# A change to a kernel

A Trainium2 kernel in raw Bass. Each change is traced through the code before it is run; then its result is given, and at the end why.

## The inputs

From the reference program:

~~~python
kernel_name = 'mk_seq_preln_d1_jaxref_r4_102af7'
~~~

The reference program's inputs, by name, type and shape:

~~~text
L0_attn_x: float32 [8, 512, 256]
L0_attn_qkv_w: float32 [768, 256]
L0_attn_out_w: float32 [256, 256]
L0_ffn_w1_w: float32 [1024, 256]
L0_ffn_w1_s: float32 [1024]
L0_ffn_w2_w: float32 [1024, 256]
L0_ffn_w2_s: float32 [1024]
L0_ffn_h1_w: float32 [1024, 1024]
L0_ffn_h1_s: float32 [1024]
L0_ffn_h2_w: float32 [1024, 1024]
L0_ffn_h2_s: float32 [1024]
L0_ffn_w3_w: float32 [256, 1024]
L0_ffn_w3_s: float32 [256]
~~~

## The kernel

This version passes the check below. Parts that the changes do not touch are left out, as marked.

~~~python
import concourse.bass as bass
from concourse import mybir
from contextlib import ExitStack
F32 = mybir.dt.float32
F32R = mybir.dt.float32r
U16 = mybir.dt.uint16
I32 = mybir.dt.int32
ALU = mybir.AluOpType
ACT = mybir.ActivationFunctionType
AX = mybir.AxisListType
P = 128
NB, SEQ, EMB = 8, 512, 256
HEADS, HD = 16, 16
HID = 1024
NT = SEQ // P
NF = EMB // P
NH = HID // P
HPT = P // HD
NGLOB = 4
SCALE = HD ** -0.5
LN_EPS = 1e-5
FAR_OFF = 3.0e38
UH = 4
UNITS = NT * HEADS // UH
GROUPS = HEADS // UH
LATER = UNITS - GROUPS
FAR = UNITS - 2 * GROUPS
KEYS = 2 * P
COLS = KEYS + NGLOB
SM_RING = 3
STAT_RING = 4
PARTS = 4
PAIRS = HEADS // 2
SPLIT_SCALE = (-SCALE, 1.0)
Q_PARTS, K_PARTS = (0, 0, 1, 1), (2, 3, 2, 3)
SAVES = PARTS
# ... lines 37 to 40 left out
HALF = SEQ // 2
STEPS = UNITS + NT
SLOTS, SLOT = NH, HID
H1_AT, H2_AT, DN_AT, UP_AT = 0, NH, 2 * NH, 2 * NH + 2
CHUNKS = UP_AT + 4
# ... lines 46 to 58 stand in the diff
        engine.wait_ge(semaphore, value)
def layer_kernel(nc, x, qkvT, outT, ffn_w, ffn_s, s3row, rope, mask, small, out):
# ... lines 61 to 65 left out
    W_UP, W_H1 = 0, 2 * NF * HID
    W_H2 = W_H1 + NH * HID
    W_DN = W_H2 + NH * HID
    def chunk_of_weights(n):
        if n < DN_AT:
            layer, m = divmod(n, NH)
            at = (W_H1, W_H2)[layer]
            return ffn_w[:, at:at + NH * HID].rearrange("p (k o) -> p k o", o=HID)[:, :, m * P:(m + 1) * P]
        if n < UP_AT:
            at = W_DN + (n - DN_AT) * SLOT
            return ffn_w[:, at:at + SLOT].rearrange("p (k o) -> p k o", o=P)
        m = 2 * (n - UP_AT)
        return ffn_w[:, W_UP:W_H1].rearrange("p (u o) -> p u o", o=HID)[:, :, m * P:(m + 2) * P]
    ctx = ExitStack()
    with ctx:
        def sem(name):
            return ctx.enter_context(nc.semaphore(name))
        base = (nc.sbuf_base + 31) // 32 * 32
        arena_bytes = (nc.sbuf_usable_end - base) // 32 * 32 - 64
        ctx.enter_context(nc.sbuf_tensor("arena", [P, arena_bytes // 4], F32))
        used = [base]
        def sb(name, shape, dt=F32, at=None):
            size = 4
            for n in shape[1:]:
                size *= n
            if at is None:
                at = used[0]
                used[0] = (at + size + 31) // 32 * 32
                assert used[0] <= base + arena_bytes, (name, used[0] - base, arena_bytes)
            return nc.alloc_sbuf_tensor_at(name, shape, dt, offset=at)
        W = sb("W", [P, SLOTS, SLOT], F32R)
# ... lines 97 to 99 left out
        b_at = used[0]
# ... lines 101 to 103 left out
        a_act = sb("a_act", [P, NH, SEQ], at=a_at + NH * SEQ * 4)
        b_sum = sb("b_sum", [P, NH, SEQ], at=b_at)
        b_act = sb("b_act", [P, NH, SEQ], at=b_at + NH * SEQ * 4)
        x2_hi = sb("x2_hi", [P, NF, SEQ], F32R, at=b_at)
# ... lines 108 to 117 stand in the diff
        rot = sb("rot", [P, 2, SEQ], at=x_at)
        x1 = sb("x1", [P, NT, EMB])
        y_at = used[0]
        y_acc = sb("y_acc", [P, NT, EMB])
# ... lines 122 to 124 left out
        xnT = sb("xnT", [P, NF, SEQ])
        q = sb("q", [P, NF, SEQ])
        k_at = used[0]
        k = sb("k", [P, NF, SEQ])
        xn2 = sb("xn2", [P, NT, EMB], at=k_at)
# ... lines 130 to 135 stand in the diff
        xnG = sb("xnG", [P, NF, HEADS, NGLOB])
# ... lines 137 to 152 left out
        ve2 = sb("ve2", [P, NT])
# ... lines 154 to 160 stand in the diff
        s3 = sb("s3", [P, EMB])
        cos_sin = sb("cos_sin", [P, 2, SEQ])
        msk = sb("msk", [P, 2, KEYS])
        consts = sb("consts", [P, small.shape[1]])
        vg_mask = sb("vg_mask", [HEADS * NGLOB, HEADS])
        at = 0
# ... lines 167 to 170 left out
        minus_half = consts[:, at:at + 1]
        at += 1
        assert at + UH * NGLOB + 4 * UH == small.shape[1]
        def unit_scores(n, lo=0, hi=KEYS):
            return Sm[:, n % SM_RING, :, lo:hi]
        bank = [ctx.enter_context(nc.psum_tensor(f"bank{i}", [P, 512], F32)) for i in range(8)]
# ... lines 177 to 190 stand in the diff
        x1_loaded = sem("x1_loaded")
        y_copied = sem("y_copied")
        y_stored = sem("y_stored")
        split_saved = [[sem(f"split_saved{f}{kind}") for kind in "qk"] for f in range(NF)]
# ... lines 195 to 197 left out
        low_added = sem("low_added")
        low_summed = sem("low_summed")
        low_found = sem("low_found")
        low_ready = sem("low_ready")
# ... lines 202 to 221 left out
        v_done = sem("v_done")
        v_kept = sem("v_kept")
# ... lines 224 to 263 left out
        down_done = sem("down_done")
# ... lines 265 to 271 stand in the diff
            return r + 2 < NB
# ... lines 273 to 276 left out
        def _(sp):
            def save_split(b, f, kind):
                sp.wait_ge(split_done, 2 * NF * b + 2 * f + kind + 1)
                if b >= 2:
                    if kind:
                        sp.wait_ge(k_stacked[f], 16 * (b - 1))
                    else:
                        sp.wait_ge(q_stacked[f], 32 * NT * (b - 1))
# ... lines 285 to 291 stand in the diff
                used = UNITS * b + GROUPS * (t - 1) + GROUPS // NF * (f + 1)
                wait(sp, s_done, 2 * used)
                pairs = slice(f * PAIRS // NF, (f + 1) * PAIRS // NF)
                for half in range(2):
                    rows = slice(half * PARTS * HD, (half + 1) * PARTS * HD)
                    sp.dma_start(Qs[rows, pairs, half, :].bitcast(F32),
                                 qk_scratch[b % 2][f][0].rearrange("s p c -> p s c")[rows, :, t * P:(t + 1) * P])\
                        .then_inc(q_stacked[f], 16)
            def load_keys(b, f):
                sp.wait_ge(split_saved[f][1], 16 * SAVES * (b + 1))
                wait(sp, s_done, HALVES * b)
                sp.dma_start(Ks[:, f * PAIRS // NF:(f + 1) * PAIRS // NF, :].bitcast(F32),
                             qk_scratch[b % 2][f][1].rearrange("s p c -> p s c")).then_inc(k_stacked[f], 16)
            def load_first_stacks(b):
                for f in range(NF):
                    load_queries(b, 0, f)
                    load_keys(b, f)
            def save_weights(n):
                src = chunk_of_weights(n)
                sp.dma_start(w_scratch[:, n * SLOT:(n + 1) * SLOT].rearrange("p (k o) -> p k o", o=src.shape[2]), src)\
                    .then_inc(scratch_written[n], 16)
            def load_weights(n, slot):
# ... lines 314 to 329 stand in the diff
            def load_x1(b):
# ... lines 331 to 338 left out
            def copy_x1(b):
                if b:
                    sp.wait_ge(y_stored, 16 * NT * b)
                else:
                    sp.wait_ge(low_summed, CHECKS + 1)
                sp.wait_ge(x1_added, NT * (b + 1))
# ... lines 345 to 350 stand in the diff
                    if r >= 0:
                        sp.wait_ge(deep_done, deep + n + 1)
                        if n < NH:
                            load_weights(H2_AT + n, n)
                        elif n - NH in DN_SLOTS:
                            load_weights(DN_AT + n - NH, n - NH)
                        elif r + 1 < NB:
                            if n - NH in UP_SLOTS:
# ... lines 359 to 394 stand in the diff
            for n in OTHERS[4:]:
                save_weights(n)
# ... lines 397 to 412 left out
        def _(pe):
            def misc_free(r, name):
                if r == -2:
# ... lines 416 to 422 stand in the diff
                    else:
                        before = (r - 1, "n3") if r >= 0 else (-2, "vg")
# ... lines 425 to 432 left out
                wait(pe, done, count)
            def ln1_transposes(r, half):
                b = r + 2
                misc_free(r, f"t{half}")
                for t in (2 * half, 2 * half + 1):
                    pe.wait_ge(xn1_done, NT * b + t + 1)
                    for f in range(NF):
                        mm = nc.tensor.transpose(MISC[:, f * 2 * P + t % 2 * P:f * 2 * P + (t % 2 + 1) * P],
                                                 x_in[:, t, f * P:(f + 1) * P], ident)
                mm.then_inc(ln1_turned, 1)
            def qk_projection(r, n):
                b, f, kind = r + 2, n // 2, n % 2
                if b:
                    misc_free(r, f"qk{n}")
                if n == 0:
                    pe.wait_ge(xnT_done, NF * (b + 1))
                col = kind * EMB + f * P
                for kk in range(NF):
                    mm = nc.tensor.matmul(qk_bank(b, n)[:, :], qkv_w[:, kk, col:col + P], xnT[:, kk, :],
                                          start=(kk == 0), stop=(kk == NF - 1))
                mm.then_inc(qk_done, 1)
            def global_scores(r):
# ... lines 455 to 457 left out
                for i in range(2):
                    for f in range(NF):
                        col = (i * NF + f) * HPT * NGLOB
# ... lines 461 to 475 stand in the diff
                b = r + 2
                misc_free(r, "vg")
                pe.wait_ge(xg_done, b + 1)
                for kk in range(NF):
                    mm = nc.tensor.matmul(MISC[0:HEADS * NGLOB, 0:EMB],
                                          xnG[:, kk, :, :].rearrange("p h j -> p (h j)"),
                                          qkv_w[:, kk, 2 * EMB:3 * EMB], start=(kk == 0), stop=(kk == NF - 1))
                mm.then_inc(vg_done, 1)
# ... lines 484 to 527 left out
            def weighted_values(a, n):
# ... lines 529 to 544 left out
                if g == GROUPS - 1:
# ... lines 546 to 552 left out
                    for f in range(NF):
                        mm = nc.tensor.transpose(
# ... lines 555 to 557 left out
            def out_projection(r, i):
# ... lines 559 to 561 left out
                for f in range(NF):
                    mm = nc.tensor.matmul(MISC[:, 0:EMB], featT[:, f, i * P:(i + 1) * P], out_w[:, f, :],
                                          start=(f == 0), stop=(f == NF - 1))
                mm.then_inc(o_done, 1)
            def ln2_transposes(r, i):
# ... lines 567 to 569 left out
                for f in range(NF):
                    mm = nc.tensor.transpose(MISC[:, f * P:(f + 1) * P], xn2[:, i, f * P:(f + 1) * P], ident)
                mm.then_inc(ln2_turned, 1)
            def gated_tile(r, s, general):
                half, m = s // NH, s % NH
                if s < 4:
                    if r:
# ... lines 577 to 582 stand in the diff
                    pe.wait_ge(x2lo_done, NT * r + NT // 2 * (half + 1))
                slot = UP_SLOTS[m // 2]
                if half == 0 and m % 2 == 0:
                    if r:
                        pe.wait_ge(w_loaded[slot], 16 * 3 * r)
                    elif m == 0:
                        pe.wait_ge(w_placed, SLOTS)
                cols = slice(half * HALF, (half + 1) * HALF)
                for u in range(2):
                    for kk in range(NF):
                        col = ((u * NF + kk) * 2 + m % 2) * P
                        lhsT = W[:, slot, col:col + P]
                        for part, h in enumerate((x2_hi, x2_lo)):
# ... lines 596 to 598 left out
                            mm = nc.tensor.matmul(bank[DOWN_BANKS[s % 4]][:, u * HALF:(u + 1) * HALF],
# ... lines 600 to 630 left out
            def down_tile(r, t, general):
# ... lines 632 to 638 left out
                if t == 0:
                    for slot in DN_SLOTS:
                        pe.wait_ge(w_loaded[slot], 16 * (3 * r + 2))
                for kk in range(NH):
                    if t == 0:
                        pe.wait_ge(deep_split, DEEP * r + NH + kk + 1)
                    rhs = W[:, kk // 4, kk % 4 * EMB:(kk % 4 + 1) * EMB]
                    for part, h in enumerate((a_hi, a_lo)):
# ... lines 647 to 649 left out
                        mm = nc.tensor.matmul(bank[DOWN_BANKS[t]][:, 0:EMB], lhsT,
                                              rhs.bitcast(F32) if general else rhs,
# ... lines 652 to 657 stand in the diff
                    scores(a, n)
                if with_f and n < DEEP:
                    deep_quarter(r, n, 0, general)
# ... lines 661 to 674 left out
                if with_f and n < DEEP:
# ... lines 676 to 686 stand in the diff
                        out_projection(r, i)
                    if n == 13:
# ... lines 689 to 699 stand in the diff
            ln1_transposes(-2, 1)
            pe.wait_ge(qkv_loaded, 16)
            for n in range(2 * NF):
                qk_projection(-2, n)
# ... lines 704 to 726 stand in the diff
                act.wait_ge(ln1_turned, NF * (r + 2) + half + 1)
                nc.scalar.copy(xnT[:, :, half * HALF:(half + 1) * HALF],
                               MISC[:, :].rearrange("p (f q) -> p f q", f=NF)).then_inc(xnT_done, 1)
# ... lines 730 to 737 stand in the diff
                if b:
                    act.wait_ge(pv_done, UNITS * b)
                else:
                    act.wait_ge(v_zeroed, 2)
                for t in range(NT):
# ... lines 743 to 749 stand in the diff
                act.wait_ge(s_free, HALVES * a + 2 * n + 2)
# ... lines 751 to 765 left out
            def keep_globals(a, i):
                act.wait_ge(glob_turned, 2 * a + i + 1)
                wait(act, pv_done, UNITS * a + (3 * GROUPS if i else 0))
                nc.scalar.copy(PgT[:, :], MISC[0:HEADS * NGLOB, 0:P]).then_inc(glob_kept, 1)
# ... lines 770 to 775 left out
            def keep_x2hi(a, i):
# ... lines 777 to 785 stand in the diff
                else:
                    act.wait_ge(late_seen, SLOTS - 1)
                    halves = seen[:, :].bitcast(U16)[:, 0:2 * SLOT:2]
                wait(act, low_summed, n)
                nc.scalar.activation(halves if n == CHECKS else junk[:, :], halves, ACT.Copy,
                                     accum_out=low_sum[:, n:n + 1]).then_inc(low_summed, 1)
            def gated(r):
                def up_hi(s):
                    half, m = s // NH, s % NH
                    cols = slice(half * HALF, (half + 1) * HALF)
                    act.wait_ge(mul_done, GATED * r + s + 1)
                    nc.scalar.copy(a_hi[:, m, cols], a_act[:, m, cols]).then_inc(uphi_done, 1)
# ... lines 798 to 807 left out
                up_hi(GATED - 1)
# ... lines 809 to 818 stand in the diff
                        if n == 14:
# ... lines 820 to 832 left out
                    if with_f and n % NH == 6 and n < 2 * NH:
# ... lines 834 to 852 stand in the diff
                gated(r)
                beside_attention(r)
        @block.vector
        def _(dve):
            def ln1_stats(b, t):
                if t == 0:
                    dve.wait_ge(x_loaded, 16 * (b + 1))
# ... lines 860 to 862 left out
            def ln1_apply(b, t):
                dve.wait_ge(rstd1_done, NT * b + t + 1)
                nc.vector.tensor_scalar(x_in[:, t, :], x_in[:, t, :], mv1[:, t, 0:1], rstd1[:, t:t + 1],
                                        ALU.subtract, ALU.mult).then_inc(xn1_done, 1)
            def rotary(b, n):
                dst = (q, k)[n % 2][:, n // 2, :]
                dve.wait_ge(qk_done, 2 * NF * b + n + 1)
                if n >= 2:
                    dve.wait_ge(rope_done, 2 * NF * b + n - 1)
                nc.vector.tensor_tensor(dst, qk_bank(b, n)[:, :], cos_sin[:, 0, :], ALU.mult).then_inc(cos_done, 1)
                nc.vector.stream_shuffle(rot[:, n % 2, :], qk_bank(b, n)[:, :], [p ^ 1 for p in range(32)])\
                    .then_inc(rot_done, 1)
# ... lines 875 to 882 stand in the diff
                nc.vector.tensor_tensor(
                    Kg[:, :, :, :], k[:, :, 0:NGLOB].unsqueeze(2).broadcast_to([P, NF, HPT, NGLOB]),
                    headmask.unsqueeze(1).unsqueeze(3).broadcast_to([P, NF, HPT, NGLOB]), ALU.mult).then_inc(kg_done, 1)
            def keep_global_scores(b):
                dve.wait_ge(g_done, b + 1)
                wait(dve, gs_current, b)
# ... lines 889 to 925 left out
            def inverse_sums(a, i):
                dve.wait_ge(exp_done, UNITS * a + GROUPS * (i + 1))
                wait(dve, rinv_spread, NT * a + i)
                nc.vector.reciprocal(rinv[:, :], rowsum[:, i % 2, :]).then_inc(rinv_done, 1)
# ... lines 930 to 935 stand in the diff
                dve.wait_ge(pv_done, UNITS * a + GROUPS * (i + 1))
                nc.vector.tensor_copy(inv_sum[:, :], bank[7][:, EMB:2 * EMB]).then_inc(inv_done, 1)
# ... lines 938 to 942 left out
            def residual(a, i):
# ... lines 944 to 946 left out
                nc.vector.tensor_tensor(x1[:, i, :], x1[:, i, :], MISC[:, 0:EMB], ALU.add).then_inc(x1_added, 1)
# ... lines 948 to 951 left out
            def ln2_apply(a, i):
                dve.wait_ge(rstd2_done, NT * a + i + 1)
                nc.vector.tensor_scalar(xn2[:, i, :], x1[:, i, :], mv2[:, i, 0:1], rstd2[:, i:i + 1],
                                        ALU.subtract, ALU.mult).then_inc(xn2_done, 1)
# ... lines 956 to 960 left out
            def keep_sum(r, n):
                layer, m = n // NH, n % NH
                dve.wait_ge(deep_done, DEEP * r + n + 1)
                nc.vector.tensor_scalar((b_sum, a_sum)[layer][:, m, :], bank[n % 2][:, :],
                                        scales[:, 2 + layer, m:m + 1], None, ALU.mult).then_inc(sum_kept, 1)
            def finish_y(r, t):
                ps = bank[DOWN_BANKS[t]][:, 0:EMB]
                dve.wait_ge(down_done, NT * r + t + 1)
                nc.vector.tensor_tensor(ps, ps, s3[:, :], ALU.mult).then_inc(down_scaled, 1)
# ... lines 970 to 972 left out
                nc.vector.tensor_tensor(y_acc[:, t, :], y_acc[:, t, :], ps, ALU.add).then_inc(y_done, 1)
# ... lines 974 to 991 stand in the diff
                    if s == 2:
                        ln2_apply(r, NT - 1)
                    dve.wait_ge(silu_done, GATED * r + s + 1)
                    nc.vector.scalar_tensor_tensor(a_act[:, m, half * HALF:(half + 1) * HALF],
                                                   bank[DOWN_BANKS[s % 4]][:, HALF:SEQ], scales[:, 1, m:m + 1],
                                                   silu[:, s % 4, :], ALU.mult, ALU.mult).then_inc(mul_done, 1)
                    if s == 2:
                        keep_x2lo(r, NT - 1)
# ... lines 1000 to 1010 stand in the diff
# ... lines 1011 to 1023 left out
                        if n == UNITS + 1:
                            ln2_apply(a, 2)
                        if n in (UNITS + 2, UNITS + 3):
                            keep_x2lo(a, n - UNITS - 1)
# ... lines 1028 to 1047 stand in the diff
                    finish_y(r, NT - 1)
                if with_q:
# ... lines 1050 to 1058 left out
            for n in range(2 * NF):
                rotary(0, n)
                if n:
                    split_lo(0, n - 1)
            global_keys(0)
            split_lo(0, 2 * NF - 1)
# ... lines 1065 to 1073 stand in the diff
        @block.gpsimd
        def _(pool):
            def rsqrt(b, t, mv, ve, rstd, stats, ve_done, done):
# ... lines 1077 to 1079 left out
                nc.gpsimd.tensor_tensor(rstd[:, t:t + 1], ve[:, t:t + 1], minus_half, ALU.pow).then_inc(done, 1)
# ... lines 1081 to 1088 left out
            def rotary(b, n):
                dst = (q, k)[n % 2][:, n // 2, :]
                pool.wait_ge(rot_done, 2 * NF * b + n + 1)
                nc.gpsimd.tensor_tensor(rot[:, n % 2, :], rot[:, n % 2, :], cos_sin[:, 1, :], ALU.mult)\
                    .then_inc(sin_done, 1)
                pool.wait_ge(sin_done, 2 * NF * b + n + 1)
                pool.wait_ge(cos_done, 2 * NF * b + n + 1)
                nc.gpsimd.tensor_tensor(dst, dst, rot[:, n % 2, :], ALU.add).then_inc(rope_done, 1)
# ... lines 1097 to 1116 left out
            def pack_global(a, n):
                i, g = n // GROUPS, n % GROUPS
                pool.wait_ge(exp_done, UNITS * a + n + 1)
                if g == 0:
                    wait(pool, glob_turned, 2 * (a - 1) + i - 1)
                nc.gpsimd.tensor_copy(Pg[:, i - 2, g // 2, :, g % 2, :], Sm[:, n % SM_RING, :, KEYS:COLS])\
# ... lines 1123 to 1130 stand in the diff
                    pool.wait_ge(kg_done, a + 2)
# ... lines 1132 to 1139 stand in the diff
                for m in range(*GELU_TILES[part]):
                    nc.gpsimd.tensor_tensor(lo[:, m, :], full[:, m, :], hi[:, m, :].bitcast(F32), ALU.subtract)\
                        .then_inc(deep_split, 1)
            def gated(r):
                ln2(r, NT - 1)
                for s in range(GATED):
                    half, m = s // NH, s % NH
                    cols = slice(half * HALF, (half + 1) * HALF)
                    pool.wait_ge(uphi_done, GATED * r + s + 1)
                    nc.gpsimd.tensor_tensor(a_lo[:, m, cols], a_act[:, m, cols], a_hi[:, m, cols].bitcast(F32),
                                            ALU.subtract).then_inc(up_split, 1)
# ... lines 1151 to 1156 stand in the diff
                    if with_a:
                        if 2 * GROUPS <= n + 1 < UNITS:
                            place_global(a, n + 1)
                        if (i := tile_at(n, 5)) is not None:
# ... lines 1161 to 1172 stand in the diff
                        deep_lo(r, n // NH, 1)
                    if with_a and 2 * GROUPS <= n - 1 < UNITS:
                        pack_global(a, n - 1)
                    if with_q and n == UNITS:
                        take_global_scores(b)
# ... lines 1178 to 1181 left out
            for half in range(2):
                rows = slice((1 - half) * PARTS * HD, (2 - half) * PARTS * HD)
                wait(pool, q_zeroed, half)
                nc.gpsimd.memset(Qs[rows, :, half, :].bitcast(F32), 0.0).then_inc(q_zeroed, 1)
# ... lines 1186 to 1189 left out
            pool.wait_ge(rope_loaded, 16)
# ... lines 1191 to 1197 stand in the diff
                gated(r)
                beside_attention(r)
# ... lines 1200 to 1208 left out
def masks(np):
    qi, kj = np.arange(P)[:, None], np.arange(P)[None, :]
    before, own = np.where(kj >= qi, 0.0, FAR_OFF), np.where(kj <= qi, 0.0, FAR_OFF)
# ... lines 1212 to 1215 left out
    minus_half = np.full((P, 1), -0.5, np.float32)
    pick = np.zeros((P, UH * NGLOB), np.float32)
    pick[:NGLOB] = np.tile(np.eye(NGLOB, dtype=np.float32), (1, UH))
    vg = np.zeros((P, 2, UH, 2), np.float32)
# ... lines 1220 to 1232 left out
    order = (heads[:, None] * HD + np.arange(HD)[None, :]).reshape(-1)
    qkv = given["L0_attn_qkv_w"]
    qkv = np.concatenate([qkv[:2 * EMB], qkv[2 * EMB:][order]], 0)
    ffn_w = np.concatenate([tiled(given[f"L0_ffn_{n}_w"].T).reshape(P, -1) for n in ("w1", "w2", "h1", "h2", "w3")], 1)
# ... lines 1237 to 1252 left out
~~~

## The check

Each version is built for the chip and then run in the instruction-level simulator with its race detector on. The run must end, and the outputs must be finite and agree with the reference within bounds. A version can fail by a data race, a semaphore race, a deadlock, NaN or inf, wrong values, a read of memory that it has not written, or a refusal by the build. The simulator fills memory that was never written with NaN and refuses most reads of bytes that still belong to an earlier tile. The race detector takes semaphore waits and drains, with what follows from them, as order. Queue order serves between TensorE's matmuls and transposes, except in the row-tile case below; on another engine it does not order a compute instruction's write after an earlier compute instruction's read, whatever the distance. It also counts as data races, when nothing orders them, two engines on one PSUM bank and 32-partition quadrant, reads included; two matmuls from different row tiles of one tiling mode into one bank and quadrant; and two Pool instructions in which different Q7 cores both read or both write the same 16 partitions, the cores being counted from each operand's start partition. A wait on an engine's compute instruction covers its earlier compute instructions. Most reads of SBUF or PSUM bytes last written under another tensor's name are refused, padding included.

## Change 1, to the kernel above

~~~diff
--- before.py
+++ after.py
@@ -46,13 +46,15 @@
 DN_SLOTS, UP_SLOTS = (0, 1), (2, 3, 4, 5)
 FIRST = {0: H1_AT, 1: H1_AT + 1, 2: UP_AT, 3: UP_AT + 1, 4: UP_AT + 2, 5: UP_AT + 3, 6: H1_AT + 6, 7: H1_AT + 7}
 OTHERS = [n for n in range(CHUNKS) if n not in FIRST.values()]
-EARLY = 6
-CHECKS = (SLOTS + EARLY) // 2
+CHECKS = (SLOTS + 6) // 2
+SHIFT, KNOWN = 3, UNITS
 DOWN_BANKS = (2, 3, 0, 1)
 GELU_TILES = ((0, 4), (4, 6), (6, 7), (7, 8))
 BEFORE = ("t0", "t1", "gs", "vg")
 ROUND = ("t0", "t1", "qk0", "qk1", "qk2", "qk3", "o0", "gs", "o1", "pg0", "o2", "n0", "pg1", "n1", "n2", "o3",
          "vg", "n3")
+OPENING = ("t0", "t1", "qk0", "qk1", "o0", "qk2", "qk3", "gs", "o1", "pg0", "o2", "n0", "pg1", "n1", "n2", "o3",
+           "vg", "n3")
 LN1_STEPS, QK_STEP, GS_STEP = (1, 2), 3, 8
 def wait(engine, semaphore, value):
     if value > 0:
@@ -108,10 +110,11 @@
         x2_lo = sb("x2_lo", [P, NF, SEQ], F32R, at=b_at + NF * SEQ * 4)
         silu = sb("silu", [P, 4, HALF], at=b_at + 2 * NF * SEQ * 4)
         stage_a = sb("stage_a", [P, SLOTS, SLOT], at=a_at)
-        stage_b = sb("stage_b", [P, EARLY, SLOT], at=b_at + 2 * NF * SEQ * 4)
+        stage_b = sb("stage_b", [P, 6, SLOT], at=b_at + 2 * NF * SEQ * 4)
         Ks = sb("Ks", [P, PAIRS, SEQ], F32R)
         Qs = sb("Qs", [P, PAIRS, 2, P], F32R)
         Sm = sb("Sm", [P, SM_RING, UH, COLS])
+        pt_at = used[0]
         PT = sb("PT", [P, 2, 2, UH, P])
         x_at = used[0]
         x_in = sb("x_in", [P, NT, EMB])
@@ -130,6 +133,7 @@
         v_even = sb("v_even", [P, NT, EMB])
         v_odd = sb("v_odd", [P, NT, EMB])
         split = sb("split", [P, 4, SEQ], F32R)
+        split_first = sb("split_first", [P, 4, SEQ], F32R, at=pt_at)
         inv_sum = sb("inv_sum", [P, EMB])
         rinv_wide = sb("rinv_wide", [P, HEADS, HD])
         Vg = sb("Vg", [HEADS * NGLOB, EMB])
@@ -154,7 +158,7 @@
         rstd2 = sb("rstd2", [P, NT])
         low_sum = sb("low_sum", [P, CHECKS + 1])
         low_all = sb("low_all", [P, 1])
-        low_int = sb("low_int", [1, 1], I32)
+        exact_int = sb("exact_int", [1, 1], I32)
         qkv_w = sb("qkv_w", [P, NF, 3 * EMB])
         out_w = sb("out_w", [P, NF, EMB])
         scales = sb("scales", [P, 4, NH])
@@ -177,14 +181,23 @@
         MISC = bank[6]
         def qk_bank(b, n):
             return MISC if b else bank[n]
+        def v_bank(b, t):
+            if b == 1:
+                return bank[t // 2][:, t % 2 * EMB:(t % 2 + 1) * EMB]
+            return bank[4 + t % 2][:, 0:EMB]
+        def parts_of(b, f):
+            return split_first if (b, f) == (0, 1) else split
         consts_loaded = sem("consts_loaded")
         qkv_loaded = sem("qkv_loaded")
         rope_loaded = sem("rope_loaded")
+        msk_loaded = sem("msk_loaded")
         attn_loaded = sem("attn_loaded")
         scratch_written = [sem(f"scratch_written{n}") for n in range(CHUNKS)]
         w_loaded = [sem(f"w_loaded{n}") for n in range(SLOTS)]
-        stage_loaded = [sem(f"stage_loaded{n}") for n in range(CHECKS)]
-        late_loaded = [sem(f"late_loaded{n}") for n in range(SLOTS)]
+        h1_staged = [sem(f"h1_staged{n}") for n in range(2)]
+        up_staged = sem("up_staged")
+        dn_staged = sem("dn_staged")
+        h2_staged = [sem(f"h2_staged{n}") for n in range(NH // 2)]
         w_placed = sem("w_placed")
         late_seen = sem("late_seen")
         x_loaded = sem("x_loaded")
@@ -265,7 +278,7 @@
         down_scaled = sem("down_scaled")
         y_done = sem("y_done")
         block = ctx.enter_context(nc.Block())
-        N_CONST = 4
+        N_CONST = 3
         def has_a(r):
             return r + 1 < NB
         def has_q(r):
@@ -285,7 +298,7 @@
                 rows = qk_scratch[b % 2][f][kind].rearrange("s (e a d) c -> a s e d c", e=2, a=PARTS)
                 for part, source in enumerate((Q_PARTS, K_PARTS)[kind]):
                     sp.dma_start(rows[part].rearrange("s e d c -> (s e) d c"),
-                                 split[:, source, :].bitcast(F32)).then_inc(split_saved[f][kind], 16)
+                                 parts_of(b, f)[:, source, :].bitcast(F32)).then_inc(split_saved[f][kind], 16)
             def load_queries(b, t, f):
                 if t == 0:
                     sp.wait_ge(split_saved[f][0], 16 * SAVES * (b + 1))
@@ -314,16 +327,6 @@
                 sp.wait_ge(scratch_written[n], 16)
                 sp.dma_start(W[:, slot, :].bitcast(F32), w_scratch[:, n * SLOT:(n + 1) * SLOT])\
                     .then_inc(w_loaded[slot], 16)
-            def stage_weights(j):
-                src = chunk_of_weights(FIRST[j] if j < SLOTS else OTHERS[j - SLOTS])
-                dst = stage_a[:, j, :] if j < SLOTS else stage_b[:, j - SLOTS, :]
-                sp.dma_start(dst.rearrange("p (k o) -> p k o", o=src.shape[2]), src).then_inc(stage_loaded[j // 2], 16)
-            def stage_late(j):
-                sp.wait_ge(low_summed, j // 2 + 1)
-                sp.wait_ge(w_placed, j + 1)
-                src = chunk_of_weights(OTHERS[EARLY + j])
-                sp.dma_start(stage_a[:, j, :].rearrange("p (k o) -> p k o", o=src.shape[2]), src)\
-                    .then_inc(late_loaded[j], 16)
             def load_x(b):
                 wait(sp, rope_done, 2 * NF * b)
                 sp.dma_start(x_in[:, :, :], x_v[b]).then_inc(x_loaded, 16)
@@ -345,6 +348,7 @@
                 sp.dma_start(y_acc[:, :, :], x1[:, :, :]).then_inc(y_copied, 16)
             def beside_attention(r):
                 deep = max(r, 0) * DEEP
+                shift = 0 if r >= 0 else SHIFT
                 for n in range(UNITS):
                     if has_a(r) and n % 2 and n < LATER:
                         load_queries(r + 1, n // GROUPS + 1, n % GROUPS // 2)
@@ -359,36 +363,39 @@
                                 load_weights(UP_AT + UP_SLOTS.index(n - NH), n - NH)
                             else:
                                 load_weights(H1_AT + n - NH, n - NH)
-                    if r == -1:
-                        if n < SLOTS:
-                            stage_late(n)
-                        elif n < SLOTS + 4:
-                            save_weights(OTHERS[n - SLOTS])
                     if r == 0 and 4 <= n < 4 + SLOTS:
                         save_weights(FIRST[n - 4])
-                    if has_q(r):
+                    if r >= 0 and has_q(r):
                         if n in (4, 5, 6, 7):
                             save_split(r + 2, (n - 4) // 2, n % 2)
                         if n == 8 and r + 3 < NB:
                             load_x(r + 3)
+                    if r == -1:
+                        if n in (9, 11, 12, 13):
+                            save_split(1, n // 12, int(n in (11, 13)))
+                        if n == 12:
+                            load_x(2)
+                        if n >= 14:
+                            save_weights(OTHERS[2 * n - 28])
+                            save_weights(OTHERS[2 * n - 27])
                 if has_q(r):
                     load_first_stacks(r + 2)
             sp.dma_start(x_in[:, :, :], x_v[0]).then_inc(x_loaded, 16)
             sp.dma_start(consts[:, :], small).then_inc(consts_loaded, 16)
             sp.dma_start(qkv_w[:, :, :], qkvT).then_inc(qkv_loaded, 16)
             sp.dma_start(cos_sin[:, :, :], rope).then_inc(rope_loaded, 16)
-            for j in range(SLOTS):
-                stage_weights(j)
-            sp.dma_start(msk[:, :, :], mask).then_inc(attn_loaded, 16)
+            sp.dma_start(msk[:, :, :], mask).then_inc(msk_loaded, 16)
+            for kind in range(2):
+                save_split(0, 0, kind)
+            save_split(0, 1, 0)
+            load_queries(0, 0, 0)
+            load_keys(0, 0)
+            save_split(0, 1, 1)
+            load_queries(0, 0, 1)
+            load_keys(0, 1)
             sp.dma_start(out_w[:, :, :], outT).then_inc(attn_loaded, 16)
             sp.dma_start(scales[:, :, :], ffn_s).then_inc(attn_loaded, 16)
             sp.dma_start(s3[:, :], s3row.broadcast_to([P, EMB])).then_inc(attn_loaded, 16)
-            for j in range(SLOTS, SLOTS + EARLY):
-                stage_weights(j)
-            for f in range(NF):
-                for kind in range(2):
-                    save_split(0, f, kind)
-            load_first_stacks(0)
             load_x(1)
             load_x1(0)
             beside_attention(-1)
@@ -416,7 +423,7 @@
                     order, n = BEFORE, BEFORE.index(name)
                     before = (r, order[n - 1]) if n else None
                 else:
-                    order = [u for u in ROUND if has_q(r) or u[0] in "opn"]
+                    order = [u for u in (ROUND if r >= 0 else OPENING) if has_q(r) or u[0] in "opn"]
                     n = order.index(name)
                     if n:
                         before = (r, order[n - 1])
@@ -461,15 +468,18 @@
                         mm = nc.tensor.matmul(MISC[:, col:col + HPT * NGLOB], q[:, f, (i + 2) * P:(i + 3) * P],
                                               Kg[:, f, :, :].rearrange("p h j -> p (h j)"), start=True, stop=True)
                 mm.then_inc(g_done, 1)
-            def v_projection(r):
+            def v_projection(r, tiles=range(NT)):
                 b = r + 2
-                for t in range(NT):
-                    if t < 2:
+                for t in tiles:
+                    if b == 1:
+                        if t == 0:
+                            pe.wait_ge(low_ready, 1)
+                    elif t < 2:
                         wait(pe, (prev_kept, cur_kept)[t], (LATER, UNITS)[t] * (b - 1))
                     else:
                         pe.wait_ge(v_kept, 2 * NT * b + 2 * (t - 1))
                     for kk in range(NF):
-                        mm = nc.tensor.matmul(bank[4 + t % 2][:, 0:EMB], xnT[:, kk, t * P:(t + 1) * P],
+                        mm = nc.tensor.matmul(v_bank(b, t), xnT[:, kk, t * P:(t + 1) * P],
                                               qkv_w[:, kk, 2 * EMB:3 * EMB], start=(kk == 0), stop=(kk == NF - 1))
                     mm.then_inc(v_done, 1)
             def values_of_first(r):
@@ -577,6 +587,8 @@
                         pe.wait_ge(y_done, NT * (r - 1) + s + 1)
                     elif s == 0:
                         pe.wait_ge(s_free, HALVES)
+                    elif s == 2:
+                        pe.wait_ge(v_kept, 2 * NT * 2)
                 else:
                     pe.wait_ge(mul_done, GATED * r + s - 3)
                 if m == 0:
@@ -652,6 +664,7 @@
                                               start=(kk == 0 and part == 0), stop=(kk == NH - 1 and part == 1))
                 mm.then_inc(down_done, 1)
             def step(r, n, general):
+                nq = n if r >= 0 else n - SHIFT
                 a, with_a, with_q, with_f = r + 1, has_a(r), has_q(r), r >= 0
                 t, u = n - T_LAG, n - PV_LAG
                 if with_a and n < UNITS:
@@ -676,11 +689,11 @@
                     deep_quarter(r, n, 3, general)
                 if with_f and n >= DEEP:
                     down_tile(r, n - DEEP, general)
-                if with_q and n in LN1_STEPS:
-                    ln1_transposes(r, n - LN1_STEPS[0])
-                if with_q and 0 <= n - QK_STEP < 2 * NF:
-                    qk_projection(r, n - QK_STEP)
-                if with_q and n == GS_STEP:
+                if with_q and nq in LN1_STEPS:
+                    ln1_transposes(r, nq - LN1_STEPS[0])
+                if with_q and 0 <= nq - QK_STEP < 2 * NF:
+                    qk_projection(r, nq - QK_STEP)
+                if with_q and nq == GS_STEP:
                     global_scores(r)
                 if with_a:
                     if (i := tile_at(n, 7)) is not None:
@@ -689,11 +702,14 @@
                         turn_globals(r, 0)
                     if n in (UNITS + 1, UNITS + 2):
                         ln2_transposes(r, n - UNITS)
-            def beside_attention(r, general):
-                for n in range(STEPS):
+            def beside_attention(r, general, first=0):
+                for n in range(first, STEPS):
                     step(r, n, general)
+                    if r == -1 and n >= UNITS:
+                        v_projection(r, [n - UNITS])
                 if has_q(r):
-                    v_projection(r)
+                    if r >= 0:
+                        v_projection(r)
                     values_of_first(r)
             pe.wait_ge(consts_loaded, 16)
             ln1_transposes(-2, 0)
@@ -704,23 +720,26 @@
             v_projection(-2)
             global_scores(-2)
             values_of_first(-2)
-            beside_attention(-1, False)
-            pe.wait_ge(low_found, 1)
-            nc.tensor.matmul(bank[0][0:1, 0:1], low_all[:, :], minus_half, start=True, stop=True)\
-                .then_inc(low_added, 1)
+            for n in range(KNOWN):
+                if n == KNOWN - 1:
+                    pe.wait_ge(low_found, 1)
+                    nc.tensor.matmul(bank[0][0:1, 0:1], low_all[:, :], minus_half, start=True, stop=True)\
+                        .then_inc(low_added, 1)
+                step(-1, n, False)
             pe.wait_ge(low_ready, 1)
-            low_bits = pe.value_load(low_int[0:1, 0:1], min_val=0, max_val=1)
+            exact = pe.value_load(exact_int[0:1, 0:1], min_val=0, max_val=1)
             def rounds(general):
+                beside_attention(-1, general, KNOWN)
                 for r in range(NB):
                     for s in range(GATED):
                         if s == 3:
                             ln2_transposes(r - 1, NT - 1)
                         gated_tile(r, s, general)
                     beside_attention(r, general)
-            with pe.If(low_bits):
+            with pe.If(exact):
+                rounds(False)
+            with pe.Else():
                 rounds(True)
-            with pe.Else():
-                rounds(False)
         @block.scalar
         def _(act):
             def keep_xnT(r, half):
@@ -730,8 +749,11 @@
             def split_hi(r, n):
                 b, f, kind = r + 2, n // 2, n % 2
                 act.wait_ge(rope_done, 2 * NF * b + n + 1)
-                wait(act, split_saved[1 - f][kind], 16 * SAVES * (b + f))
-                nc.scalar.activation(split[:, 2 * kind, :], (q, k)[kind][:, f, :], ACT.Copy,
+                if (b, f) == (1, 0):
+                    act.wait_ge(split_saved[0][kind], 16 * SAVES)
+                elif b:
+                    act.wait_ge(split_saved[1 - f][kind], 16 * SAVES * (b + f))
+                nc.scalar.activation(parts_of(b, f)[:, 2 * kind, :], (q, k)[kind][:, f, :], ACT.Copy,
                                      scale=SPLIT_SCALE[kind]).then_inc(qkhi_done, 1)
             def keep_v(r):
                 b = r + 2
@@ -743,7 +765,7 @@
                     act.wait_ge(v_done, NT * b + t + 1)
                     for unit, v in enumerate((v_even, v_odd)):
                         half = lambda tile: tile.rearrange("p (c u d) -> p c u d", u=2, d=HD)[:, :, unit, :]
-                        nc.scalar.copy(half(v[:, t, :]), half(bank[4 + t % 2][:, 0:EMB])).then_inc(v_kept, 1)
+                        nc.scalar.copy(half(v[:, t, :]), half(v_bank(b, t))).then_inc(v_kept, 1)
             def exponentials(a, n):
                 i, g, r = n // GROUPS, n % GROUPS, n % STAT_RING
                 c0, c1 = (0 if i else P), (COLS if i > 1 else KEYS)
@@ -777,9 +799,28 @@
                 act.wait_ge(ln2_turned, NT * a + i + 1)
                 nc.scalar.copy(x2_hi[:, :, i * P:(i + 1) * P],
                                MISC[:, 0:EMB].rearrange("p (f q) -> p f q", f=NF)).then_inc(x2hi_done, 1)
+            def stage_later(n):
+                if n == 0:
+                    act.dma_start(stage_b[:, 0:4, :].rearrange("p s c -> p (s c)"), ffn_w[:, W_UP:W_H1])\
+                        .then_inc(up_staged, 16)
+                if n == 1:
+                    act.dma_start(stage_b[:, 4:6, :].rearrange("p s c -> p (s c)"), ffn_w[:, W_DN:W_DN + 2 * SLOT])\
+                        .then_inc(dn_staged, 16)
+                if 2 <= n < 2 + NH // 2:
+                    j = n - 2
+                    if j == 0:
+                        act.wait_ge(low_summed, SLOTS // 2)
+                        act.wait_ge(w_placed, 4)
+                    act.dma_start(stage_a[:, 2 * j:2 * j + 2, :].rearrange("p s c -> p (s c)"),
+                                  ffn_w[:, W_H2 + 2 * j * SLOT:W_H2 + 2 * (j + 1) * SLOT]).then_inc(h2_staged[j], 16)
             def check_weights(n):
                 if n < CHECKS:
-                    act.wait_ge(stage_loaded[n], 32)
+                    if n % 2 == 0 and n < 4:
+                        act.wait_ge(h1_staged[n // 2], 16)
+                    elif n == 4:
+                        act.wait_ge(up_staged, 16)
+                    elif n == 6:
+                        act.wait_ge(dn_staged, 16)
                     words = stage_a[:, 2 * n:2 * n + 2, :] if n < SLOTS // 2 else stage_b[:, 2 * n - SLOTS:2 * n - SLOTS + 2, :]
                     words = words.rearrange("p s c -> p (s c)").bitcast(U16)
                     halves = words[:, 0:4 * SLOT:2]
@@ -809,10 +850,13 @@
             def beside_attention(r):
                 a, with_a, with_q, with_f = r + 1, has_a(r), has_q(r), r >= 0
                 for n in range(STEPS):
-                    if with_q and n - 1 in LN1_STEPS:
-                        keep_xnT(r, n - 1 - LN1_STEPS[0])
-                    if with_q and 0 <= n - QK_STEP - 2 < 2 * NF:
-                        split_hi(r, n - QK_STEP - 2)
+                    nq = n if r >= 0 else n - SHIFT
+                    if r == -1:
+                        stage_later(n)
+                    if with_q and nq - 1 in LN1_STEPS:
+                        keep_xnT(r, nq - 1 - LN1_STEPS[0])
+                    if with_q and 0 <= nq - QK_STEP - 2 < 2 * NF:
+                        split_hi(r, nq - QK_STEP - 2)
                     if with_f and n in (NH, 2 * NH):
                         gelu(r, n // NH - 1, 3)
                     if with_a:
@@ -834,19 +878,27 @@
                         gelu(r, n // NH, 1)
                     if with_f and n % NH == 7 and n < 2 * NH:
                         gelu(r, n // NH, 2)
-                    if r == -1 and n == UNITS:
+                    if r == -1 and n in (4, 5, 6):
+                        check_weights(n)
+                    if r == -1 and n == 13:
                         check_weights(CHECKS)
                 if with_q:
                     keep_v(r)
+            act.wait_ge(x_loaded, 16)
+            for n in range(2):
+                act.dma_start(stage_a[:, 4 * n:4 * n + 4, :].rearrange("p s c -> p (s c)"),
+                              ffn_w[:, W_H1 + 4 * n * SLOT:W_H1 + 4 * (n + 1) * SLOT]).then_inc(h1_staged[n], 16)
             keep_xnT(-2, 0)
             keep_xnT(-2, 1)
-            for n in range(2 * NF):
-                split_hi(-2, n)
-                if n:
-                    check_weights(n - 1)
+            split_hi(-2, 0)
+            split_hi(-2, 1)
+            check_weights(0)
+            split_hi(-2, 2)
+            check_weights(1)
+            split_hi(-2, 3)
             keep_v(-2)
-            for n in range(2 * NF - 1, CHECKS):
-                check_weights(n)
+            check_weights(2)
+            check_weights(3)
             act.wait_ge(attn_loaded, 16 * N_CONST)
             beside_attention(-1)
             for r in range(NB):
@@ -875,8 +927,8 @@
             def split_lo(b, n):
                 f, kind = n // 2, n % 2
                 dve.wait_ge(qkhi_done, 2 * NF * b + n + 1)
-                nc.vector.scalar_tensor_tensor(split[:, 2 * kind + 1, :], (q, k)[kind][:, f, :], SPLIT_SCALE[kind],
-                                               split[:, 2 * kind, :].bitcast(F32), ALU.mult, ALU.subtract)\
+                nc.vector.scalar_tensor_tensor(parts_of(b, f)[:, 2 * kind + 1, :], (q, k)[kind][:, f, :],
+                                               SPLIT_SCALE[kind], parts_of(b, f)[:, 2 * kind, :].bitcast(F32), ALU.mult, ALU.subtract)\
                     .then_inc(split_done, 1)
             def global_keys(b):
                 dve.wait_ge(rope_done, 2 * NF * (b + 1))
@@ -930,6 +982,9 @@
             def keep_cur(a, n):
                 dve.wait_ge(cur_turned, UNITS * a + n + 1)
                 wait(dve, pv_done, UNITS * a + n - 1)
+                if a == 0 and n == 0:
+                    for kind in range(2):
+                        dve.wait_ge(split_saved[1][kind], 16 * SAVES)
                 nc.vector.tensor_copy(PT[:, n % 2, 1, :, :].rearrange("p c q -> p (c q)"), bank[5][:, :])\
                     .then_inc(cur_kept, 1)
             def keep_heads(a, i):
@@ -974,18 +1029,20 @@
             def look_at_late(j):
                 if j == 1:
                     dve.wait_ge(low_summed, CHECKS)
-                    dve.wait_ge(late_loaded[0], 16)
+                    dve.wait_ge(h2_staged[0], 16)
                 else:
                     dve.wait_ge(late_seen, j - 1)
-                dve.wait_ge(late_loaded[j], 16)
+                    if j % 2 == 0:
+                        dve.wait_ge(h2_staged[j // 2], 16)
                 words = [stage_a[:, i, :].bitcast(I32) for i in (0, j)]
                 nc.vector.tensor_tensor(seen[:, :], words[0] if j == 1 else seen[:, :], words[1], ALU.bitwise_or)\
                     .then_inc(late_seen, 1)
             def low_bits():
                 dve.wait_ge(low_summed, CHECKS + 1)
                 nc.vector.tensor_reduce(low_all[:, :], low_sum[:, :], AX.X, ALU.max).then_inc(low_found, 1)
+            def no_low_bits():
                 dve.wait_ge(low_added, 1)
-                nc.vector.tensor_scalar(low_int[:, :], bank[0][0:1, 0:1], 0.0, None, ALU.is_lt).then_inc(low_ready, 1)
+                nc.vector.tensor_scalar(exact_int[:, :], bank[0][0:1, 0:1], 0.0, None, ALU.is_ge).then_inc(low_ready, 1)
             def gated(r):
                 for s in range(GATED):
                     half, m = s // NH, s % NH
@@ -1000,11 +1057,14 @@
             def beside_attention(r):
                 a, b, with_a, with_q, with_f = r + 1, r + 2, has_a(r), has_q(r), r >= 0
                 for n in range(STEPS):
+                    nq = n if r >= 0 else n - SHIFT
+                    if r == -1 and n == 14:
+                        low_bits()
                     if with_f and 0 <= n - 1 < DEEP:
                         keep_sum(r, n - 1)
-                    if with_q and 0 <= n - QK_STEP - 1 < 2 * NF:
-                        rotary(b, n - QK_STEP - 1)
-                    if with_q and n == GS_STEP + 1:
+                    if with_q and 0 <= nq - QK_STEP - 1 < 2 * NF:
+                        rotary(b, nq - QK_STEP - 1)
+                    if with_q and nq == GS_STEP + 1:
                         keep_global_scores(b)
                     if with_a:
                         if (i := tile_at(n, 7)) is not None:
@@ -1028,20 +1088,22 @@
                     if with_f and 0 <= n - DEEP - 1 < NT:
                         finish_y(r, n - DEEP - 1)
                     if with_q:
-                        if n == 0:
+                        if nq == 0:
                             for t in range(NT):
                                 ln1_stats(b, t)
-                        if n == 1:
+                        if nq == 1:
                             for t in range(NT):
                                 ln1_apply(b, t)
-                        if 0 <= n - QK_STEP - 2 < 2 * NF:
-                            split_lo(b, n - QK_STEP - 2)
-                        if n == GS_STEP:
+                        if 0 <= nq - QK_STEP - 2 < 2 * NF:
+                            split_lo(b, nq - QK_STEP - 2)
+                        if nq == GS_STEP:
                             global_keys(b)
                         if n == UNITS:
                             take_global_min(b)
-                    if r == -1 and 1 <= n - 4 < SLOTS:
-                        look_at_late(n - 4)
+                    if r == -1 and 1 <= n - 5 < SLOTS:
+                        look_at_late(n - 5)
+                    if r == -1 and n == KNOWN - 1:
+                        no_low_bits()
                 if with_a:
                     residual(a, NT - 1)
                 if with_f:
@@ -1065,9 +1127,9 @@
             keep_global_scores(0)
             take_global_min(0)
             keep_vg(0)
+            dve.wait_ge(msk_loaded, 16)
             dve.wait_ge(attn_loaded, 16 * N_CONST)
             beside_attention(-1)
-            low_bits()
             for r in range(NB):
                 gated(r)
                 beside_attention(r)
@@ -1123,8 +1185,7 @@
                     .then_inc(pg_done, 1)
             def ln2(a, i):
                 rsqrt(a, i, mv2, ve2, rstd2, mv2_done, ve2_done, rstd2_done)
-                if i >= NT - 2:
-                    return
+            def ln2_apply(a, i):
                 pool.wait_ge(rstd2_done, NT * a + i + 1)
                 if i == 0 and a + 1 < NB:
                     pool.wait_ge(split_done, 2 * NF * (a + 2))
@@ -1132,8 +1193,15 @@
                 nc.gpsimd.tensor_scalar(xn2[:, i, :], x1[:, i, :], mv2[:, i, 0:1], rstd2[:, i:i + 1],
                                         ALU.subtract, ALU.mult).then_inc(xn2_done, 1)
             def place_weights(slot):
-                pool.wait_ge(stage_loaded[slot // 2], 32)
-                nc.gpsimd.tensor_copy(W[:, slot, :], stage_a[:, slot, :]).then_inc(w_placed, 1)
+                if slot in UP_SLOTS:
+                    pool.wait_ge(up_staged, 16)
+                    j = UP_SLOTS.index(slot)
+                    src = stage_b[:, 0:4, j * 2 * P:(j + 1) * 2 * P]
+                else:
+                    for n in range(2):
+                        pool.wait_ge(h1_staged[n], 16)
+                    src = stage_a[:, :, slot * P:(slot + 1) * P]
+                nc.gpsimd.tensor_copy(W[:, slot, :].rearrange("p (k o) -> p k o", o=src.shape[2]), src).then_inc(w_placed, 1)
             def deep_lo(r, layer, part):
                 hi, lo, full = ((b_hi, b_lo, b_act), (a_hi, a_lo, a_act))[layer]
                 pool.wait_ge(gelu_done, 2 * len(GELU_TILES) * r + len(GELU_TILES) * layer + part + 1)
@@ -1151,6 +1219,9 @@
             def beside_attention(r):
                 a, b, with_a, with_q, with_f = r + 1, r + 2, has_a(r), has_q(r), r >= 0
                 for n in range(STEPS):
+                    nq = n if r >= 0 else n - SHIFT
+                    if r == -1 and n in (4, 5, 6, 7):
+                        place_weights(UP_SLOTS[n - 4])
                     if with_f and n in (NH, 2 * NH):
                         deep_lo(r, n // NH - 1, 2)
                         deep_lo(r, n // NH - 1, 3)
@@ -1161,12 +1232,16 @@
                             spread_rinv(a, i)
                         if n < UNITS + 1 and (i := tile_at(n, 8)) is not None:
                             ln2(a, i)
-                    if with_q and n == 0:
+                            if r >= 0 and i < 2:
+                                ln2_apply(a, i)
+                        if r == -1 and n in (14, 15):
+                            ln2_apply(a, n - 14)
+                    if with_q and nq == 0:
                         ln1(b)
-                    if with_q and n == QK_STEP:
+                    if with_q and nq == QK_STEP:
                         spread_first(b)
-                    if with_q and 0 <= n - QK_STEP - 1 < 2 * NF:
-                        rotary(b, n - QK_STEP - 1)
+                    if with_q and 0 <= nq - QK_STEP - 1 < 2 * NF:
+                        rotary(b, nq - QK_STEP - 1)
                     if with_f and n % NH == 5 and n < 2 * NH:
                         deep_lo(r, n // NH, 0)
                     if with_f and n % NH == 6 and n < 2 * NH:
@@ -1191,7 +1266,8 @@
             for n in range(2 * NF):
                 rotary(0, n)
             for slot in range(SLOTS):
-                place_weights(slot)
+                if slot not in UP_SLOTS:
+                    place_weights(slot)
             take_global_scores(0)
             beside_attention(-1)
             for r in range(NB):
~~~

### Trace

1. The hunks in order.
- Constants: EARLY becomes the literal 6; SHIFT=3, KNOWN=16 and the MISC order OPENING are added.
- Layout: `split_first` is placed at `pt_at`, over PT; `exact_int` replaces `low_int`.
- Helpers: `v_bank` puts batch 1's values into halves of banks 0 and 1; `parts_of` selects `split_first` for (0,1). Staging semaphores are replaced; `msk_loaded` is added; N_CONST is 3.
- SP: staging leaves this queue, and the batch 1 saves move to n=9, 11, 12, 13.
- PE: `v_projection` takes tiles; round -1 is shifted by 3; the low-bit matmul comes before step 15, and steps 16 to 19 move inside the If.
- ACT: it issues the weight DMAs; checks and splits are rearranged.
- DVE: mask wait, PT wait, earlier `low_bits`, new `no_low_bits`.
- Pool: `place_weights` takes strided sources; `ln2_apply` is split out.

2. Weight layout. ACT loads `stage_a[:, 4n:4n+4]` from W_H1 as raw rows k of HID columns. `place_weights(6)` reads `stage_a[:, :, 768:896]`, shape [P,8,128], which is the old `[:, :, m*P:(m+1)*P]` for m=6. UP slot 2 reads `stage_b[:, 0:4, 0:256]`, shape [P,4,256], matching chunk UP_AT. Slots 0, 1, 6, 7 wait on both h1 semaphores; slots 2 to 5 wait on `up_staged`. The values are placed correctly.

3. Checks. H1 has 8 slots, UP 4, DN 2 and H2 8, which is 22 = CHUNKS. `check_weights(0..3)` reads `stage_a`, 4 and 5 read UP, and 6 reads DN after `dn_staged`. Is H2 loaded over `stage_a` too early? `act.wait_ge(low_summed, SLOTS // 2)` and `act.wait_ge(w_placed, 4)` come first. The Pool prologue places exactly 4 slots, so both readers are done. Closed.

4. Late look. DVE runs j=1..7 at n=6..12. j=1 waits for low_summed 7, which ACT's check 6 at the end of its step 6 supplies. ACT's check 7 at n=13 waits for late_seen 7, given at DVE n=12. `low_bits` at DVE n=14 waits for low_summed 8. Each crossing goes from an earlier or equal step to a later point; the printed lines show no cycle.

5. Low-bit flag. PE waits for low_found, writes `bank[0][0:1, 0:1]`, runs step 15, then waits for low_ready. DVE reads it at the end of its step 15. `is_ge` of a sum that is zero gives 1, so `If(exact)` takes `rounds(False)`. The inversion is consistent. Batch 1's first value tile waits `pe.wait_ge(low_ready, 1)`, so the DVE read precedes that write to bank 0.

6. `split_first`. It has 4*512*4 = 8192 bytes, and PT has 2*2*4*128*4 = 8192. SP saves it by `parts_of(0,1)`. DVE's `keep_cur(0,0)` waits for both split_saved[1] counts at 64 before writing PT. ACT's writes of the other half of PT have their waits left out. Since the first previous block belongs to a later unit, nothing printed contradicts order.

7. Batch 1 saves. SP n=9: `save_split(1,0,0)` waits for split_done 5, which DVE gives at n=8 (nq=5). ACT's split 2 at n=10 waits for split_saved[0][0] at 128, supplied by n=9. SP n=11 first needs 12 units scored, and PE scores unit 11 at the head of step 11; ACT's split 3 stands at n=11 and needs that save. PE's scores need earlier units to be drained and the queries that SP loads at earlier n, as far as printed. No deadlock appears.

8. MISC order. qk0..qk3 fall at n=6..9. With the offset 7, o0 falls at n=7 after qk1 in the same step; gs at n=11 stands before o1. OPENING lists them the same way. N_CONST=3 matches the three attn_loaded DMAs.

9. Value tiles of batch 1. `v_bank(1,t)` gives bank 0 columns 0:256 for t=0, bank 0 256:512 for t=1, bank 1 0:256 for t=2, bank 1 256:512 for t=3. PE issues t=0..3 at the ends of steps 16, 17, 18, 19. For b == 1 the only wait is the one at t=0; the branch `pe.wait_ge(v_kept, ...)` is skipped. Does the reader wait for the whole bank?

10. The reader is `keep_v(-1)`. It waits `act.wait_ge(pv_done, UNITS * b)`, that is 16, then per tile `act.wait_ge(v_done, NT * b + t + 1)`. For t=2 that is 7, which the tile 2 matmul reaches. ACT then copies `bank[1][:, 0:256]` twice, while PE may write tile 3 into `bank[1][:, 256:512]`. All 128 partitions are used by both, so bank and quadrants are the same.

11. Could an earlier ACT wait already cover tile 3? It would have to be on an instruction issued at or after tile 3's matmul. On PE that is tile 3 itself (v_done 8), then `values_of_first(-1)`, then the gated tiles of round 0. pv_done 16 comes from `weighted_values` inside `step`, and all 20 `step` calls are issued before tile 3. ACT's printed loop waits, those for `ln2_turned` for tiles up to 2, exponentials and globals among them, need nothing that PE issues after its last `step` call. Parts of the loop are left out, but nothing printed there waits for the vg matmul.

12. Could PE instead wait for the copies? Tile 3 would need v_kept at 2*NT+6. The printed `v_projection` has no such wait; step 19's remaining work concerns attention, not v_kept. The wait added in `gated_tile`, `pe.wait_ge(v_kept, 2 * NT * 2)` at s=2, protects only the later reuse of bank 0. Thus neither direction is ordered: disjoint columns, one bank. The Trainium skill's PSUM page states that a TensorE write and a ScalarE read of one bank and quadrant collide even at disjoint columns.

13. Tiles 0 and 1 share bank 0 in the same way. Whether pv_done 16 covers tile 1 depends on PV_LAG, which is left out. The pair 2/3 does not depend on it.

14. Weighing. Weights, flag, `split_first` and MISC order close as far as printed. Batch 1's value banks do not: ACT's read of tile 2 and PE's write of tile 3 in bank 1 have no semaphore between them on any schedule. The forecast is a race report on that PSUM bank.

Verdict before the run: it fails with a data race (chance of passing: 8 in 100).

### Result

The version failed with a data race.

~~~text
PsumBankConflict: PSUM bank conflict (core 0): PE WRITE(bank1) and the earlier Activation READ(bank1) both use PSUM bank 1, partitions 0-31, and nothing orders them: the earlier instruction is Activation instruction #123 and engine PE is only synchronized with Activation instructions through #117.
Prior Instruction I-17397 : ACT TensorCopy out=[dt.float32@v_odd_79_set+528:[[1024, 128], [32, 8], [1, 16]]] in=[dt.float32@bank1_set+16:[[512, 128], [32, 8], [1, 16]]]  update:S[v_kept]++1
Current Instruction I-1731 :  PE Matmult out=[dt.float32@bank1_set+256:[[512, 128], [1, 256]]] in=[dt.float32@qkv_w_107_set+512:[[1536, 128], [1, 256]], dt.float32@xnT_74_set+384:[[1024, 128], [1, 128]]] start_tensor_calc=True stop_tensor_calc=False tile_size=(128, 128) tile_position=(0, 0) 
~~~

## Trying a fix

Steps 9, 10 and 12 of the trace found this. Activation #123 is the second copy of tile 2 (v_odd+528, bank1+16); the PE matmul is tile 3 (bank1+256, xnT+384); PE is synchronized only through #117. A repair must order each pair sharing a bank: holding copies until both tiles are written costs PE no wait.

~~~diff
--- before.py
+++ after.py
@@ -763,5 +763,5 @@
                     act.wait_ge(v_zeroed, 2)
                 for t in range(NT):
-                    act.wait_ge(v_done, NT * b + t + 1)
+                    act.wait_ge(v_done, NT * b + (t // 2 * 2 + 2 if b == 1 else t + 1))
                     for unit, v in enumerate((v_even, v_odd)):
                         half = lambda tile: tile.rearrange("p (c u d) -> p c u d", u=2, d=HD)[:, :, unit, :]
~~~

For batch 1 the copies of tiles 0 and 1 now wait for v_done 6, and those of tiles 2 and 3 for 8, so no PE write to the bank remains when ACT reads it. PE issues all four tiles without waiting for v_kept, so no cycle arises. The next writes, gated tiles 2 and 3, wait for v_kept 16, the exact total. Later rounds may still hide another fault, since the run stopped here. Chance of passing: 80 in 100.

The patched version passed the check.

The run confirms that waiting for both tiles of a bank closes the conflict and that nothing else fails in the simulator; the patched version was not run on a chip. The patch cures the fault. It gives up the overlap of tile 2's copies with PE's work up to and including tile 3's matmul, and keeps the packing. The waits for tiles 0 and 1 were not tested apart from those for 2 and 3.

## Why change 1 failed

The rule is that a TensorE write and a ScalarE read of one bank and quadrant need an order even at disjoint columns. It comes from the message and from the skill's PSUM page, which measured such pairs as collisions; a chip running them together would raise the error and may read wrong data. Before the change consecutive tiles alternated between banks 4 and 5, and tiles 2 and 3 waited for `v_kept` of the tile two before.

The trace in hindsight. The forecast was right, with the right pair, and steps 9 to 12 decided it. Step 6 has a loose reason: "Since the first previous block belongs to a later unit" rests on left-out lines. Step 7's "as far as printed" and step 8's position of o0 depend on left-out code too. Step 13 left tiles 0 and 1 open; their matmuls and copies had run before the reported pair, and nothing was reported on bank 0; the repair covers both pairs. The patched version differs from the failing one only in that wait, so the other doubts (staging, `split_first`, MISC order) are settled for the simulator on the inputs it ran. The sense of the flag rests on step 5: a run takes only one branch of `pe.If(exact)`, and the patched version's pass alone does not show which. Step 12 is false in one word: the `gated_tile` wait at s=2 does not protect "only" bank 0. It asks for all 16 copies, and s=3, which follows it on PE, writes bank 1 (`DOWN_BANKS[3]`). The conclusion stands, because that wait comes after tile 3.

To carry over. When PSUM tiles on the same partitions are packed two to a bank, check that the reader of the first half waits for the write of the second half, or that this write waits for the read; disjoint columns do not separate engines.
